# A change to a kernel

A Trainium2 kernel in Tile for eight cores. Each change is traced through the code before it is run; then its result is given, and at the end why.

## The inputs

From the reference program:

~~~python
kernel_name = 'mk_sandwich_d1_jaxref_r4_3f0395'
_drawn_inputs = setup_float32
def setup_float32(seed: int=0):
    np.random.seed(seed)
    _w = jnp.asarray
    def _L0_attn_setup():
        import jax, jax.numpy as jnp
        import numpy as np
        D_MODEL = 256
        N_HEADS = 16
        D_HEAD = D_MODEL // N_HEADS
        SCALE = 1.0 / np.sqrt(D_HEAD).astype(np.float32)
        def _feature_map(x):
            return jax.nn.elu(x) + 1.0
        key = jax.random.key(0)
        ks = jax.random.split(key, 7)
        b, s = (4, 512)
        w = 1.0 / np.sqrt(D_MODEL).astype(np.float32)
        return {'x': jax.random.normal(ks[0], (b, s, D_MODEL), dtype=jnp.float32), 'Wq': jax.random.normal(ks[1], (D_MODEL, D_MODEL), dtype=jnp.float32) * w, 'Wk': jax.random.normal(ks[2], (D_MODEL, D_MODEL), dtype=jnp.float32) * w, 'Wv': jax.random.normal(ks[3], (D_MODEL, D_MODEL), dtype=jnp.float32) * w, 'Wo': jax.random.normal(ks[4], (D_MODEL, D_MODEL), dtype=jnp.float32) * w, 'Wg': jax.random.normal(ks[5], (N_HEADS, D_MODEL), dtype=jnp.float32) * w, 'bg': jax.random.normal(ks[6], (N_HEADS,), dtype=jnp.float32) * 0.02}
    _L0_attn_in = _L0_attn_setup()
    def _L0_ffn_setup():
        import jax, jax.numpy as jnp
        import numpy as np
        EXPERTS = 8
        TOP_K = 2
        def swiglu(x, w1, w2, w3):
            h = x @ w1
            return h * jax.nn.sigmoid(h) * (x @ w2) @ w3
        key = jax.random.key(0)
        ks = jax.random.split(key, 9)
        B, S, D = (4, 512, 256)
        H = 2 * D
        s = 0.02
        x = jax.random.normal(ks[0], (B, S, D), dtype=jnp.float32)
        gate_w = jax.random.normal(ks[1], (D, EXPERTS), dtype=jnp.float32) * s
        ew1 = jax.random.normal(ks[2], (EXPERTS, D, H), dtype=jnp.float32) * s
        ew2 = jax.random.normal(ks[3], (EXPERTS, D, H), dtype=jnp.float32) * s
        ew3 = jax.random.normal(ks[4], (EXPERTS, H, D), dtype=jnp.float32) * s
        sw1 = jax.random.normal(ks[5], (D, H), dtype=jnp.float32) * s
        sw2 = jax.random.normal(ks[6], (D, H), dtype=jnp.float32) * s
        sw3 = jax.random.normal(ks[7], (H, D), dtype=jnp.float32) * s
        return {'x': x, 'gate_w': gate_w, 'ew1': ew1, 'ew2': ew2, 'ew3': ew3, 'sw1': sw1, 'sw2': sw2, 'sw3': sw3}
    _L0_ffn_in = _L0_ffn_setup()
    _d = {'L0_attn_x': _L0_attn_in['x'], 'L0_attn_Wq': _L0_attn_in['Wq'], 'L0_attn_Wk': _L0_attn_in['Wk'], 'L0_attn_Wv': _L0_attn_in['Wv'], 'L0_attn_Wo': _L0_attn_in['Wo'], 'L0_attn_Wg': _L0_attn_in['Wg'], 'L0_attn_bg': _L0_attn_in['bg'], 'L0_ffn_gate_w': _L0_ffn_in['gate_w'], 'L0_ffn_ew1': _L0_ffn_in['ew1'], 'L0_ffn_ew2': _L0_ffn_in['ew2'], 'L0_ffn_ew3': _L0_ffn_in['ew3'], 'L0_ffn_sw1': _L0_ffn_in['sw1'], 'L0_ffn_sw2': _L0_ffn_in['sw2'], 'L0_ffn_sw3': _L0_ffn_in['sw3']}
    _x0 = _d['L0_attn_x']
    _d['L0_attn_x'] = jax.random.normal(jax.random.fold_in(jax.random.key(0), 1), (2, 2048, 256), dtype=_x0.dtype)
    del _x0
    return _d
def setup_float32(seed=0):
    import zlib
    import numpy as np
    out = dict(_drawn_inputs(seed))
    spreads = {}
    factors = {'L0_attn_bg': 2.829}
    for name, (base, spread) in spreads.items():
        noise = np.random.default_rng([zlib.crc32(name.encode()), seed]).standard_normal(out[name].shape)
        drawn = base * np.exp(spread * noise) if base else spread * noise
        out[name] = jnp.asarray(drawn.astype(out[name].dtype))
    for name, factor in factors.items():
        out[name] = (out[name] * factor).astype(out[name].dtype)
    return out
def setup_inputs():
    return {k: jnp.asarray(v).astype(jnp.bfloat16) for k, v in setup_float32(0).items()}
~~~

## The kernel

This version passes the check below. Parts that the changes do not touch are left out, as marked.

~~~python
import concourse.bass as bass
import numpy as np
from concourse import mybir
from concourse.replica_groups import get_cc_xor_peer_info
F32 = mybir.dt.float32
F16 = mybir.dt.float16
BF = mybir.dt.bfloat16
I32 = mybir.dt.int32
ACT = mybir.ActivationFunctionType
ALU = mybir.AluOpType
AX = mybir.AxisListType
NT = 4
# ... lines 13 to 18 stand in the diff
def kernel(tc, ins, outs):
    nc = tc.nc
    out = outs[0]
    groups = [list(range(8))]
    tabnp = np.zeros((8, 6), np.float32)
    for r in range(8):
        for j in range(3):
            tabnp[r, j] = 1.0 if j < r % 4 else 0.0
            tabnp[r, 3 + j] = 1.0 - tabnp[r, j]
    table = nc.inline_tensor(tabnp, name="prefix_mask")
    with (
        tc.tile_pool(name="const", bufs=1) as cst,
        tc.tile_pool(name="big", bufs=1) as big,
        tc.tile_pool(name="work", bufs=2) as wk,
        tc.tile_pool(name="work3", bufs=3) as wk3,
        tc.tile_pool(name="ps", bufs=2, space=bass.MemoryType.PSUM) as ps,
        tc.tile_pool(name="dram", bufs=1, space=bass.MemoryType.DRAM) as dram,
    ):
        x_sb = big.tile([128, NT, 256], BF, name="x_sb")
        xv = ins["L0_attn_x"][:, :, :].rearrange("b (t p) d -> p (b t) d", p=128)
        for h in range(2):
            nc.sync.dma_start(out=x_sb[:, 2 * h:2 * h + 2], in_=xv[:, 2 * h:2 * h + 2])
        wraw = {}
# ... lines 42 to 48 left out
        nc.sync.dma_start(out=bg[:], in_=ins["L0_attn_bg"][:].unsqueeze(0))
        load_w(nc.sync, "Wv")
# ... lines 51 to 55 left out
        pm = cst.tile([128, 6], F32, name="pm")
        nc.sync.dma_start(out=pm[:], in_=table[bass.ds(pid, 1), :].broadcast_to([128, 6]))
        w1a = big.tile([128, NE + 1, 2, 512], BF, name="w1a")
        w2a = big.tile([128, NE + 1, 2, 512], BF, name="w2a")
        w3a = big.tile([128, NE + 1, 4, 256], BF, name="w3a")
        w1s, w2s, w3s = ([w[:, e] for e in range(NE + 1)] for w in (w1a, w2a, w3a))
# ... lines 62 to 66 left out
        for e in range(NE + 1):
# ... lines 68 to 71 left out
            if e < NEARLY:
                load_expert(w1s[e], w2s[e], w3s[e], s1, s2, s3)
            else:
                heldback.append((w1s[e], w2s[e], w3s[e], s1, s2, s3))
# ... lines 76 to 78 left out
        def aff(ap, pattern, base, cm, fill, op=ALU.is_ge):
            nc.gpsimd.affine_select(out=ap, in_=ap, compare_op=op, fill=fill, base=base, pattern=pattern, channel_multiplier=cm)
        batch0 = nc.vector.partition_id() // 4 * 4
        vpad = big.tile([128, NS * 2 * 640], F16, name="vpad", tag="VO")
        vz = vpad[:].bitcast(F32).rearrange("p (b c) -> p b c", c=320)
        trix = cst.tile([128, 64], F16, name="trix")
        mneg = cst.tile([128, 64], F16, name="mneg")
        act1 = cst.tile([1, 2], F32, name="act1")
        nc.gpsimd.memset(act1[:], 0.0)
        nc.scalar.preload_act_table_set("natural_log_exp_and_others")
        idb = cst.tile([128, 128], BF, name="idb")
        nc.gpsimd.memset(idb[:], 1.0)
        aff(idb[:], [[1, 128]], 0, -1, 0.0, ALU.is_equal)
        eps1 = cst.tile([128, 1], F32, name="eps1")
        nc.gpsimd.memset(eps1[:], 1e-5)
        neg1 = cst.tile([128, 1], F32, name="neg1")
        nc.gpsimd.memset(neg1[:], -1.0)
        one1 = cst.tile([128, 1], F32, name="one1")
        nc.gpsimd.memset(one1[:], 1.0)
        negh = cst.tile([128, NT], F32, name="negh")
        nc.gpsimd.memset(negh[:], -0.5)
        ones1 = cst.tile([128, 128], F16, name="ones1")
        nc.gpsimd.memset(ones1[:], 1.0 / 128)
        ones = cst.tile([128, 128], F16, name="ones")
        nc.gpsimd.memset(ones[:], 1.0)
        tri_le = cst.tile([128, 128], F16, name="tri_le")
        nc.gpsimd.memset(tri_le[:], 1.0)
        aff(tri_le[:], [[1, 128]], 0, -1, 0.0)
        tri_gt = cst.tile([128, 128], F16, name="tri_gt")
        nc.gpsimd.memset(tri_gt[:], 1.0)
        aff(tri_gt[:], [[-1, 128]], -1, 1, 0.0)
        nc.gpsimd.memset(tri_gt[64:128, 0:64], 0.0)
        rowe = cst.tile([128, 2], F16, name="rowe")
        nc.gpsimd.memset(rowe[:], 0.0)
        nc.gpsimd.memset(rowe[0:64, 0:1], 1.0)
        nc.gpsimd.memset(rowe[64:128, 1:2], 1.0)
        def warm(n, tag):
            p = ps.tile([128, 4, 128], F32, name="pwarm", tag=tag)
            for _ in range(n):
                nc.tensor.matmul(p[:], lhsT=idb[:], rhs=idb[:].unsqueeze(1).broadcast_to([128, 4, 128]), start=True, stop=True)
        def stats(mv, src):
            st = wk.tile([128, 6], F32, name="st")
            nc.vector.bn_stats(st[:], src)
            nc.vector.bn_aggr(mv, st[:])
        def rstd(mv, n, name):
            rs = big.tile([128, n], F32, name=name)
            nc.vector.tensor_scalar(rs[:], mv[:, :, 1], 1e-5, None, ALU.add)
            nc.gpsimd.tensor_tensor(rs[:], rs[:], negh[:, 0:n], ALU.pow)
            return rs
        def act_rstd(dst, var):
            nc.scalar.activation(dst, var, ACT.Ln, bias=eps1[:])
            nc.scalar.activation(dst, dst, ACT.Exp, scale=-0.5)
        mv = big.tile([128, NT, 2], F32, name="mv1")
        rs = big.tile([128, NT], F32, name="rs1")
        idh = cst.tile([128, 128], F16, name="idh")
        cen = cst.tile([128, 2, 256], BF, name="cen")
        nc.vector.memset(cen[:], -1.0 / 256)
# ... lines 136 to 144 stand in the diff
        def turn(n):
            pt = ps.tile([128, 2, 2, 128], BF, name="pt", tag="mm")
            for m in range(2):
                for k in range(2):
                    nc.tensor.transpose(pt[:, k, m, :], wraw[n][:, m, k * 128:(k + 1) * 128], idb[:])
            pts[n] = pt[:].rearrange("p k m c -> p k (m c)")
            wT[n] = big.tile([128, 2, 256], BF, name="T" + n)
        xn = big.tile([128, NT, 256], F16, name="xn")
        xnT = big.tile([128, 2, 512], F16, name="xnT")
        sts = [big.tile([128, 6], F32, name=f"st1_{t}") for t in range(NT)]
        def ln_stats(t):
            nc.vector.bn_stats(sts[t][:], x_sb[:, t, :])
        def ln_agg(t):
            nc.vector.bn_aggr(mv[:, t, :], sts[t][:])
        def ln_rs(t):
            act_rstd(rs[:, t:t + 2], mv[:, t:t + 2, 1])
        def ln_out(t):
            nc.vector.tensor_scalar(xn[:, t, :], x_sb[:, t, :], mv[:, t, 0:1], rs[:, t:t + 1], ALU.subtract, ALU.mult)
            pt = ps.tile([128, 2, 128], F16, name="ptx", tag="y")
            for k in range(2):
                nc.tensor.transpose(pt[:, k, :], xn[:, t, k * 128:(k + 1) * 128], idh[:])
            nc.scalar.copy(xnT[:, :, t * 128:(t + 1) * 128], pt[:])
        bmask = cst.tile([128, 8, 16], F16, name="bmask")
        nc.gpsimd.memset(bmask[:], 1.0)
        aff(bmask[:], [[-16, 8], [0, 16]], 0, 1, 0.0)
        aff(bmask[:], [[16, 8], [0, 16]], 15, -1, 0.0)
        warm(6, "sc")
        ln_stats(0)
        ln_stats(1)
        ln_agg(0)
        ln_agg(1)
        ln_rs(0)
        ln_stats(2)
        ln_stats(3)
        turn("Wk")
        pg_ = ps.tile([128, 2, 16], BF, name="ptg", tag="y")
        for k in range(2):
            nc.tensor.transpose(pg_[:, k, :], wg_raw[:, k * 128:(k + 1) * 128], idb[0:16, 0:16])
# ... lines 183 to 198 stand in the diff
        nc.vector.tensor_scalar(par[:], par[:], 1.0 / 16, None, ALU.mult)
        gwc = cst.tile([128, 2, 8], F16, name="gwc")
        pgw = ps.tile([128, 8], F32, name="pgw", tag="sc")
        for k in range(2):
            nc.tensor.matmul(pgw[:], lhsT=ones1[:], rhs=gw[:, k, :], start=(k == 0), stop=(k == 1))
        nc.vector.scalar_tensor_tensor(gwc[:], pgw[:].unsqueeze(1).broadcast_to([128, 2, 8]), -0.5, gw[:], ALU.mult, ALU.add)
        sd = big.tile([128, NT], F32, name="sd")
        nc.vector.scalar_tensor_tensor(sd[:], mv[:, :, 1], 1e-5, rs[:], ALU.add, ALU.mult)
        nmx = big.tile([128, 2], F32, name="nmx")
        nc.vector.tensor_scalar(nmx[:], mv[:, 0:2, 0], -1.0, None, ALU.mult)
        hrep = cst.tile([16, 2, 128], F16, name="hrep")
        nc.gpsimd.memset(hrep[:], 1.0)
        aff(hrep[:].rearrange("h f (l i) -> h f l i", i=16), [[-8, 2], [-1, 8], [0, 16]], 0, 1, 0.0, ALU.is_equal)
        decx = big.tile([128, 2, 9], F32, name="decx")
        nc.gpsimd.memset(decx[:], 0.0)
        decz = big.tile([128, 2, 16, 8], F32, name="decz")
        nc.gpsimd.memset(decz[:, :, :, 0:1], 0.0)
        scan1 = cst.tile([128, 2, 9], F32, name="scan1")
        nc.gpsimd.memset(scan1[:], 0.0)
        nc.gpsimd.memset(scan1[:, :, 0:1], 1.0)
        for b in range(0, 16, 4):
            nc.gpsimd.memset(vz[:, b:b + 4, 0:256], 0.0)
        def turn_wo():
            pt = ps.tile([128, 2, 256], F32, name="ptWo", tag="y")
# ... lines 223 to 229 left out
        pz = ps.tile([128, NS, 8], F32, name="pz", tag="arg")
        for e in range(2):
            pr = slice(64 * e, 64 * e + 64)
            nc.tensor.matmul(pz[pr], lhsT=ones[0:1, 0:64], rhs=bge[:, e].unsqueeze(1).broadcast_to([1, NS, 8]), start=True, stop=False,
                             tile_position=(0, 64 * e), skip_group_check=True)
        for c in range(NS):
            for k in range(2):
                for e in range(2):
                    nc.tensor.matmul(pz[64 * e:64 * e + 64, c, :], lhsT=xnT[:, k, c * 64:(c + 1) * 64], rhs=wge[:, k, e], start=False, stop=(k == 1),
                                     tile_position=(0, 64 * e), skip_group_check=True)
        gwo = big.tile([128, 2, 8], F16, name="gwo")
        xl = big.tile([128, 6, 8], F32, name="xl")
        def router_x():
            p = late["pgx"] = ps.tile([128, 6, 8], F32, name="pgx0", tag="y")
            for t in range(NT):
# ... lines 245 to 249 left out
        def router_keep():
            nc.scalar.copy(xl[:], late["pgx"][:])
        def router_scale():
            nc.gpsimd.tensor_copy(gwo[:], xl[:, 4:6, :])
            nc.gpsimd.tensor_mul(xl[:, 0:4, :], xl[:, 0:4, :], sd[:].unsqueeze(2).broadcast_to([128, NT, 8]))
        turn("Wq")
        nc.vector.tensor_scalar(wT["Wq"][:], pts["Wq"], 0.25, None, ALU.mult)
# ... lines 257 to 261 left out
        def feat_mm(n, hf):
            p = feats[n, hf] = ps.tile([128, 512], F32, name="pq", tag="sc")
            nc.tensor.matmul(p[:], lhsT=ones1[:], rhs=ones[:].unsqueeze(1).broadcast_to([128, 4, 128]), start=True, stop=False)
# ... lines 265 to 285 left out
        def makeX(n):
            u, g = divmod(n, 4)
            nc.gpsimd.tensor_mul(X[:, n], trix[:].unsqueeze(1).unsqueeze(1).broadcast_to([128, 2, 4, 64]),
                                 lg2[:, 4 * u:4 * u + 4, :, g].rearrange("p s f -> p f s").unsqueeze(3).broadcast_to([128, 2, 4, 64]))
# ... lines 290 to 295 left out
        nc.vector.tensor_mul(lgE[:], lgv.unsqueeze(3).broadcast_to([128, NS, 8, 2]), rowe[:].unsqueeze(1).unsqueeze(1).broadcast_to([128, NS, 8, 2]))
        pe = ps.tile([128, NS * 8], F32, name="pe", tag="arg")
        nc.tensor.matmul(pe[:], lhsT=tri_gt[:], rhs=lg2[:].rearrange("p s f g -> p (s f g)"), start=True, stop=True)
        pL = ps.tile([16, 512], F32, name="pL", tag="arg")
        for c in range(NS):
            nc.tensor.matmul(pL[:, c * 64:(c + 1) * 64], lhsT=lgE[:, c].rearrange("p q e -> p (q e)"), rhs=trix[:], start=True, stop=True)
# ... lines 302 to 306 left out
        wv = wT["Wv"][:].rearrange("p k (q e j) -> p k e q j", e=2, j=16)
        pvs = []
        for u in range(2):
            p = ps.tile([128, 4, 128], F32, name="pv", tag="mm")
            pvs.append(p)
            for s in range(4):
                c = 4 * u + s
                for e in range(2):
                    for k in range(2):
                        nc.tensor.matmul(p[64 * e:64 * e + 64, s, :], lhsT=xnT[:, k, c * 64:(c + 1) * 64], rhs=wv[:, k, e],
                                         start=(k == 0), stop=(k == 1), tile_position=(0, 64 * e))
        def mask_k(hf, e, act):
# ... lines 319 to 321 left out
            else:
                nc.vector.tensor_scalar(kM[:, hf, :, e, :], src, par[:, e:e + 1], None, ALU.mult)
# ... lines 324 to 334 left out
        def kt_mm(hf, v):
            p = pkts[hf, v] = ps.tile([128, 4, 128], F16, name="pkt", tag="arg")
            for j in range(4):
                nc.tensor.transpose(p[:, j, :], kM[:, hf, 4 * v + j].rearrange("p e c -> p (e c)"), idh[:])
# ... lines 339 to 343 left out
        def decay_v(u):
            nc.vector.tensor_mul(vE[:, 4 * u:4 * u + 4].rearrange("p s q j -> p (s q) j"), pvs[u][:].rearrange("p s (q j) -> p (s q) j", j=16),
                                 E[:, 4 * u:4 * u + 4, :].rearrange("p s q -> p (s q)").unsqueeze(2).broadcast_to([128, 32, 16]))
        def put_v(u, put, es=(0, 1)):
            src = pvs[u][:].rearrange("p s (q j) -> p (s q) j", j=16)
            for e in es:
                pr = slice(64 * e, 64 * e + 64)
                put(vv[pr, u * 32:u * 32 + 32, 16 * e:16 * e + 16], src[pr])
        put_v(0, nc.scalar.copy)
        kt_put(0, 0, nc.scalar.copy)
        kt_put(0, 1, nc.scalar.copy)
        pd = ps.tile([128, 2, NS], F32, name="pd", tag="y")
# ... lines 356 to 369 left out
        def make_eL():
            for hf in range(2):
                eL.append(ps.tile([128, NS, 64], F32, name="eL", tag="mm"))
                nc.tensor.matmul(eL[hf][:], lhsT=hrep[:, hf, :], rhs=eL16[:], start=True, stop=True)
        def keep_eL():
            for hf in range(2):
                nc.scalar.copy(eLs[:, hf, :], eL[hf][:, 4:8, :].rearrange("p s c -> p (s c)"))
# ... lines 377 to 381 left out
        def kv_mm(hf, v):
            if "pS" not in late:
                late["pS"] = ps.tile([128, 2, 16, NS], F32, name="pS", tag="y")
            for j in range(4):
                for g in range(4):
                    s = 4 * v + j
                    nc.tensor.matmul(late["pS"][32 * g:32 * g + 32, hf, :, s], lhsT=kt[:, s, hf, 32 * g:32 * g + 32],
                                     rhs=vE[:, s, 4 * hf + g, :], start=True, stop=True, tile_position=(0, 32 * g))
        def core_scan():
            nc.vector.tensor_tensor_scan(*[v[:].rearrange("p f s -> p (f s)") for v in (dcp, decx, scan1)], 0.0, ALU.mult, ALU.add)
            nc.vector.tensor_copy(send[:, 32:34], dcp[:, :, 8])
        def states():
            nc.vector.tensor_tensor_scan(*[v[:].rearrange("p f j s -> p (f j s)") for v in (sti, decz, late["pS"])], 0.0, ALU.mult, ALU.add)
# ... lines 395 to 399 left out
        def pool_states(u):
            lo, hi = (1, 4) if u == 0 else (4, 8)
            for hf in range(2):
                nc.gpsimd.tensor_mul(spre[:, lo:hi, hf, :].rearrange("p s (h j) -> p s h j", h=8),
                                     sti[:, hf, :, lo - 1:hi - 1].rearrange("p j s -> p s j").unsqueeze(2).broadcast_to([128, hi - lo, 8, 16]),
                                     bmask[:].unsqueeze(1).broadcast_to([128, hi - lo, 8, 16]))
        def core_q(u):
            nc.gpsimd.tensor_mul(qcor[:].rearrange("p f (s c) -> p f s c", c=64)[:, :, 4 * u:4 * u + 4],
                                 qtil[:].rearrange("p f (s c) -> p f s c", c=64)[:, :, 4 * u:4 * u + 4],
                                 dcp[:, :, 4 * u:4 * u + 4].unsqueeze(3).broadcast_to([128, 2, 4, 64]))
# ... lines 410 to 414 left out
        def start_a():
            src = every[:, bass.ds(batch0, 3), :]
            nc.vector.tensor_mul(sa[:].rearrange("p f j c -> p c (f j)"), src[:, :, 0:32], pm[:, 0:3].unsqueeze(2).broadcast_to([128, 3, 32]))
            nc.vector.tensor_mul(dm[:], src[:, 1:3, 32:34], pm[:, 1:3].unsqueeze(2).broadcast_to([128, 2, 2]))
            for f in range(2):
                nc.gpsimd.tensor_add(dz[:, f, :, 1:3], dm[:, :, f].unsqueeze(1).broadcast_to([128, 16, 2]), pm[:, 4:6].unsqueeze(1).broadcast_to([128, 16, 2]))
        def start_b():
            nc.vector.tensor_tensor_scan(*[v[:].rearrange("p f j c -> p (f j c)") for v in (sin, dz, sa)], 0.0, ALU.mult, ALU.add)
        def start_d():
            nc.vector.tensor_mul(sinb[:].rearrange("p f (h j) -> p f h j", h=8), sin[:, :, :, 2].unsqueeze(2).broadcast_to([128, 2, 8, 16]),
                                 bmask[:].unsqueeze(1).broadcast_to([128, 2, 8, 16]))
        A = big.tile([128, 8, 2, 4, 64], F16, name="A", tag="AP")
        x1 = big.tile([128, NT, 256], F16, name="x1")
        yT = big.tile([128, 2, 2, 256], F16, name="yT")
        xn2 = big.tile([128, NT, 256], F16, name="xn2")
        x2T = big.tile([128, 2, 2, 256], F16, name="x2T")
        lgt = big.tile([128, NT, 8], F32, name="lgt")
        pys = {}
        Ds, pscs = {}, {}
        def decay(n):
            pa = ps.tile([128, 512], F32, name="pa", tag="arg")
            nc.tensor.matmul(pa[:], lhsT=tri_gt[:], rhs=X[:, n].rearrange("p f s t -> p (f s t)"), start=True, stop=False)
            nc.tensor.matmul(pa[:], lhsT=idh[:], rhs=mneg[:].unsqueeze(1).broadcast_to([128, 8, 64]), start=False, stop=True)
            D = Ds[n] = wk3.tile([128, 512], F16, name="D")
            nc.scalar.activation(D[:], pa[:], ACT.Exp)
        def scores(n):
            for j in range(2):
                pscs[n + j] = ps.tile([128, 2, 4, 64], F32, name="psc", tag="sc")
            for hf in range(2):
                for s in range(4):
                    for j in range(2):
                        u, g = divmod(n + j, 4)
                        c = u * 4 + s
                        nc.tensor.matmul(pscs[n + j][:, hf, s, :], lhsT=kM[32 * g:32 * g + 32, hf, c].rearrange("p e c -> p (e c)"),
                                         rhs=qT[32 * g:32 * g + 32, hf, c * 64:(c + 1) * 64], start=True, stop=True, tile_position=(32 * g, 0))
        def mul(n):
            nc.vector.tensor_mul(A[:, n].rearrange("p f s t -> p (f s t)"), pscs[n][:].rearrange("p f s t -> p (f s t)"), Ds[n][:])
        def values(n):
            u, g = divmod(n, 4)
            if g == 0:
                pys[u] = ps.tile([128, 2, 256], F32, name="py", tag="y")
            py = pys[u]
            for hf in range(2):
                for s in range(4):
                    c = u * 4 + s
                    nc.tensor.matmul(py[:, hf, s * 64:(s + 1) * 64], lhsT=vrow[:, c, hf, g * 128:(g + 1) * 128], rhs=A[:, n, hf, s, :],
                                     start=(g == 0 and hf == 0 and s == 0), stop=False, skip_group_check=True)
        def inter_sub(u):
            py = pys[u]
            for hf in range(2):
                for s in range(4):
                    c = u * 4 + s
                    if c:
                        nc.tensor.matmul(py[:, hf, s * 64:(s + 1) * 64], lhsT=spre[:, c, hf, :], rhs=qtil[:, hf, c * 64:(c + 1) * 64],
                                         start=False, stop=False, skip_group_check=True)
        def inter_core(u):
            py = pys[u]
            for hf in range(2):
                nc.tensor.matmul(py[:, hf, :], lhsT=sinb[:, hf, :], rhs=qcor[:, hf, u * 256:(u + 1) * 256],
                                 start=False, stop=(hf == 1), skip_group_check=True)
        def take_y(u):
            for t in range(2):
                nc.scalar.copy(yT[:, u, :, t * 128:(t + 1) * 128], pys[u][:, :, t * 128:(t + 1) * 128])
        pos, mvos, rsos, mv2s, rs2s, pgs = {}, {}, {}, {}, {}, {}
        def mid_mm(u):
            if u:
                po = ps.tile([128, 2, 256], F32, name="po", tag="mm")
                pos[u] = [po[:, t, :] for t in range(2)]
            else:
                pos[u] = [ps.tile([128, 256], F32, name=f"po{t}", tag="mm")[:] for t in range(2)]
# ... lines 485 to 487 left out
        def mid_a(u):
            mvo = mvos[u] = big.tile([128, 2, 2], F32, name=f"mvo{u}")
            rso = rsos[u] = big.tile([128, 2], F32, name=f"rso{u}")
            sts = [wk3.tile([128, 6], F32, name="st1") for _ in range(2)]
            for t in range(2):
                nc.vector.bn_stats(sts[t][:], pos[u][t])
            for t in range(2):
                nc.vector.bn_aggr(mvo[:, t, :], sts[t][:])
                if u:
                    nc.vector.tensor_scalar(rso[:, t:t + 1], mvo[:, t, 1:2], 1e-5, None, ALU.add)
# ... lines 498 to 500 left out
        def mid_b(u, ts=(0, 1)):
            for t in ts:
                T = u * 2 + t
                nc.vector.scalar_tensor_tensor(x1[:, T, :], pos[u][t], rsos[u][:, t:t + 1], x_sb[:, T, :], ALU.mult, ALU.add)
        def mid_stats(u):
# ... lines 506 to 513 left out
                mv2s[u] = mv
                return
            mv2 = mv2s[u] = big.tile([128, 2, 2], F32, name=f"mv2{u}")
            sts = [wk3.tile([128, 6], F32, name="st1") for _ in range(2)]
            for t in range(2):
                nc.vector.bn_stats(sts[t][:], x1[:, u * 2 + t, :])
            for t in range(2):
                nc.vector.bn_aggr(mv2[:, t, :], sts[t][:])
            rs2s[u] = rstd(mv2, 2, f"rs2{u}")
        def router(u):
            pg = pgs[u] = ps.tile([128, 2, 8], F32, name="pg", tag="y")
            for t in range(2):
                for k in range(2):
                    nc.tensor.matmul(pg[:, t, :], lhsT=yT[:, u, k, t * 128:(t + 1) * 128], rhs=gwo[:, k, :], start=(k == 0), stop=(k == 1))
        def mid_norm(u):
            for t in range(2):
                T = u * 2 + t
                nc.vector.tensor_scalar(xn2[:, T, :], x1[:, T, :], mv2s[u][:, t, 0:1], rs2s[u][:, t:t + 1], ALU.subtract, ALU.mult)
        def mid_c(u):
            for t in range(2):
                T = u * 2 + t
                pt = ps.tile([128, 2, 128], F16, name="ptx2", tag="mm")
                for k in range(2):
# ... lines 537 to 543 stand in the diff
        def route(u):
            mx = mxs[u] = wk.tile([128, 2, 8], F32, name="mx")
            for t in range(2):
                T = 2 * u + t
                nc.vector.scalar_tensor_tensor(lgt[:, T, :], pgs[u][:, t, :], rsos[u][:, t:t + 1], xl[:, T, :], ALU.mult, ALU.add)
        def route_b(u):
            ts = slice(2 * u, 2 * u + 2)
            mx = mxs[u]
            for t in range(2):
                nc.vector.max(out=mx[:, t, :], in_=lgt[:, 2 * u + t, :])
            ch = chs[u] = wk.tile([128, 2, 8], F16, name="ch")
            nc.vector.tensor_tensor(ch[:], lgt[:, ts, :], mx[:, :, 1:2].broadcast_to([128, 2, 8]), ALU.is_ge)
        def rank(u):
            ch = chs[u]
            pp = pps[u] = ps.tile([128, 3, 8], F32, name="pp", tag="mm")
            nc.tensor.matmul(pp[:, 0, :], lhsT=tri_le[:], rhs=ch[:, 0, :], start=True, stop=True)
            nc.tensor.matmul(pp[:, 1, :], lhsT=tri_le[:], rhs=ch[:, 1, :], start=True, stop=False)
# ... lines 561 to 575 stand in the diff
            top = wk.tile([128, 2, 8], F32, name="top")
            nc.vector.tensor_tensor(top[:], lgt[:, ts, :], mx[:, :, 0:1].broadcast_to([128, 2, 8]), ALU.is_ge)
            d2 = wk.tile([128, 2], F32, name="d2")
            nc.vector.tensor_sub(d2[:], mx[:, :, 1], mx[:, :, 0])
            w1 = wk.tile([128, 2], F32, name="w1t")
            w2 = wk.tile([128, 2], F32, name="w2t")
            nc.gpsimd.tensor_mul(d2[:], d2[:], rs2s[u][:])
            nc.gpsimd.tensor_tensor(d2[:], euler[:], d2[:], ALU.pow)
            nc.gpsimd.tensor_scalar(w1[:], d2[:], 1.0, None, ALU.add)
            nc.gpsimd.tensor_tensor(w1[:], w1[:], mone[:], ALU.pow)
            nc.gpsimd.tensor_mul(w2[:], d2[:], w1[:])
            nc.gpsimd.tensor_sub(w1[:], w1[:], w2[:])
# ... lines 588 to 604 stand in the diff
        hhs, pyes, pocs = {}, {}, {}
        def shared(u, q):
            ph = ps.tile([128, 2, 256], F32, name="ph", tag="arg")
            pu = ps.tile([128, 2, 256], F32, name="pu", tag="sc")
            for w, p in ((w1s[0], ph), (w2s[0], pu)):
                for j in range(2):
                    m = 2 * q + j
                    for k in range(2):
                        nc.tensor.matmul(p[:, j, :], lhsT=w[:, k, m * 128:(m + 1) * 128], rhs=x2T[:, u, k, :], start=(k == 0), stop=(k == 1))
            sg = wk.tile([128, 2, 256], F16, name="sg")
            nc.scalar.activation(sg[:], ph[:], ACT.Silu)
            shs[u, q] = sg, pu
        def shared_mul(u, q):
            sg, pu = shs[u, q]
            nc.vector.tensor_mul(hs[:, u, 2 * q:2 * q + 2, :], sg[:], pu[:])
        shs = {}
        def gather(u, q):
            for k in range(2):
                p = ps.tile([128, 4, CAP], F32, name="pgx", tag="arg")
                for t in range(2):
                    T = 2 * u + t
                    nc.tensor.matmul(p[:], lhsT=xn2[:, T, k * 128:(k + 1) * 128], rhs=P[:, T, 4 * q:4 * q + 4, :], start=(t == 0), stop=(t == 1))
                nc.scalar.copy(xg[:, u, k, 4 * q:4 * q + 4, :], p[:])
        def up_a(u, e):
            ph = ps.tile([128, 4, CAP], F32, name="phe", tag="arg")
            for m in range(4):
                for k in range(2):
                    nc.tensor.matmul(ph[:, m, :], lhsT=w1s[e + 1][:, k, m * 128:(m + 1) * 128], rhs=xg[:, u, k, e, :], start=(k == 0), stop=(k == 1))
            sg = sgs[u, e] = wk3.tile([128, 4, CAP], F16, name="sge")
            nc.scalar.activation(sg[:], ph[:], ACT.Silu)
        def up_b(u, e):
            pu = ps.tile([128, 4, CAP], F32, name="pue", tag="sc")
            for m in range(4):
                for k in range(2):
                    nc.tensor.matmul(pu[:, m, :], lhsT=w2s[e + 1][:, k, m * 128:(m + 1) * 128], rhs=xg[:, u, k, e, :], start=(k == 0), stop=(k == 1))
            hh = hhs[u, e] = wk.tile([128, 4, CAP], F16, name="hhe")
# ... lines 641 to 668 stand in the diff
        def fallback(u):
            with tc.If(cnts[u] > CAP):
                acc = [big.tile([128, 256], F32, name=f"acc{t}") for t in range(2)]
                for t in range(2):
                    nc.vector.memset(acc[t][:], 0.0)
                with tc.For_i(0, NE + 1) as e:
                    we = bass.ds(e, 1)
                    hd = wk.tile([128, 4, 256], F16, name="hd")
                    for q in range(2):
                        ph = ps.tile([128, 2, 256], F32, name="phd", tag="arg")
                        pu = ps.tile([128, 2, 256], F32, name="pud", tag="sc")
                        for w, p in ((w1a, ph), (w2a, pu)):
                            for j in range(2):
                                m = 2 * q + j
                                for k in range(2):
                                    nc.tensor.matmul(p[:, j, :], lhsT=w[:, we, k, m * 128:(m + 1) * 128].squeeze(1), rhs=x2T[:, u, k, :], start=(k == 0), stop=(k == 1))
                        sg = wk.tile([128, 2, 256], F16, name="sg")
                        nc.scalar.activation(sg[:], ph[:], ACT.Silu)
                        nc.vector.tensor_mul(hd[:, 2 * q:2 * q + 2, :], sg[:], pu[:])
                    for t in range(2):
                        T = 2 * u + t
                        pyo = ps.tile([128, 256], F32, name="pyo", tag="y")
                        for m in range(4):
                            nc.tensor.matmul(pyo[:], lhsT=hd[:, m, t * 128:(t + 1) * 128], rhs=w3a[:, we, m, :].squeeze(1), start=(m == 0), stop=(m == 3))
                        nc.vector.scalar_tensor_tensor(acc[t][:], pyo[:], wgt[:, T, we], acc[t][:], ALU.mult, ALU.add)
                for t in range(2):
                    nc.vector.tensor_copy(pocs[u, t][:], acc[t][:])
        fins = {}
        def final_st(u, t):
            mv3 = wk.tile([128, 1, 2], F32, name="mv3")
            st = wk.tile([128, 6], F32, name="st3")
            nc.vector.bn_stats(st[:], pocs[u, t][:])
# ... lines 701 to 710 left out
        def final_a(u, t):
            mv3, rs3 = fins[u, t]
            o = wk.tile([128, 256], F32, name="o")
            nc.vector.tensor_scalar(o[:], pocs[u, t][:], mv3[:, 0, 0:1], None, ALU.subtract)
            fins[u, t] = o, rs3
        def final_b(u, t):
            T = 2 * u + t
            o, rs3 = fins[u, t]
            nc.vector.scalar_tensor_tensor(fin[:, T, :], o[:], rs3[:], x1[:, T, :], ALU.mult, ALU.add)
        ov = out[:, :, :].rearrange("b s d -> (b s) d").rearrange("(r t p) d -> p r t d", r=8, p=128)
        def gather_out(cc, sem, lo, hi):
            allo = late["allo"]
            for arm in tc.SwitchCoreId([mybir.EngineType.Pool], n=256):
                base = arm.logical - arm.logical % 8
# ... lines 725 to 730 left out
                else:
                    cc.wait_entry_barrier(synchronizes=[])
                    n = sum(bin(get_cc_xor_peer_info(base + q, q, node_id_4=slot).peer_dma_mask).count("1") for q in range(1, 8))
                    cc.wait_inc(sem, n, acquire=[allo[:, lo // 2, :, 256 * (lo % 2):256 * (hi - lo + lo % 2)]])
        def store(lo, hi):
            allo = late["allo"]
# ... lines 737 to 745 left out
        nc.scalar.copy(decx[:, :, 1:9], pd[:])
        nc.scalar.copy(decz[:, :, :, 1:8], pd[:, :, 1:8].unsqueeze(2).broadcast_to([128, 2, 16, 7]))
# ... lines 748 to 755 left out
        put_v(1, nc.scalar.copy)
# ... lines 757 to 760 left out
        for w in (w1a, w2a, w3a):
            nc.gpsimd.memset(w[0:1, NEARLY:NE + 1, 0, 0:2], 0.0)
# ... lines 763 to 780 left out
        nc.scalar.copy(wT["Wo"][:], pts["Wo"][:])
# ... lines 782 to 786 left out
        mul(3)
        start_d()
        values(2)
        inter_sub(0)
        values(3)
        inter_core(0)
        take_y(0)
        scores(4)
        mul(4)
        decay(5)
        make_qtil(1)
        mid_mm(0)
        iota1 = cst.tile([128, NE, CAP], F16, name="iota1")
        nc.gpsimd.iota(iota1[:], pattern=[[0, NE], [1, CAP]], base=1, channel_multiplier=0, allow_small_or_imprecise_dtypes=True)
        mid_a(0)
        router(0)
        decay(6); decay(7)
        mul(5)
        values(4)
        route(0)
        mid_b(0, (0,))
        route_b(0)
# ... lines 809 to 816 stand in the diff
        mone = cst.tile([128, 2], F32, name="mone")
        nc.gpsimd.memset(mone[:], -1.0)
        values(5)
        rank(0)
        mid_stats(0)
        onehot(0, 0)
        count(0)
        scores(6)
        nc.scalar.activation(act1[0:1, 1:2], act1[0:1, 0:1], ACT.Silu)
        mid_norm(0)
        warm(4, "arg")
        gather(0, 0)
        mid_c(0)
        mul(6)
        onehot(0, 1)
        values(6)
        mul(7)
        second(0)
        late["allo"] = big.tile([128, 2, 8, 512], BF, name="allo", tag="XY")
        nc.gpsimd.memset(late["allo"][:, :, :, 0:2], 0.0)
        up_a(0, 0)
        up_b(0, 0)
        shared(0, 0)
        gather(0, 1)
        values(7)
        inter_sub(1)
# ... lines 843 to 856 stand in the diff
        mid_b(1)
        up_b(0, 2); up_a(0, 3); down(0, 1)
        with tc.collective(replica_groups=groups, shared_outs=[late["allo"][:]], sems=3) as cc:
            up_b(0, 3)
            route(1); route_b(1)
            mid_stats(1)
            up_a(0, 4)
            down(0, 2)
            up_b(0, 4); up_a(0, 5)
            rank(1)
            count(1)
            second(1)
            down(0, 3)
            mid_norm(1)
            up_b(0, 5)
            onehot(1, 0)
# ... lines 873 to 898 stand in the diff
            up_a(1, 2); down(1, 0)
# ... lines 900 to 917 stand in the diff
            store(0, 2)
            up_a(1, 7); down(1, 5)
            up_b(1, 7)
            load_count(1)
# ... lines 922 to 930 stand in the diff
            final_a(1, 0)
            final_b(1, 0)
            gather_out(cc, cc.sems[1], 2, 3)
            store(2, 3)
            final_st(1, 1)
            final_rs(1, 1)
            final_a(1, 1)
            final_b(1, 1)
            gather_out(cc, cc.sems[2], 3, 4)
            store(3, 4)
        order.__exit__(None, None, None)
~~~

## The check

Each version is built for the chip and then run in the instruction-level simulator with its race detector on. The run must end, and the outputs must be finite and agree with the reference within bounds. A version can fail by a data race, a semaphore race, a deadlock, NaN or inf, wrong values, a read of memory that it has not written, or a refusal by the build. The simulator fills memory that was never written with NaN and refuses most reads of bytes that still belong to an earlier tile. Tile gives a tile its slot at its first write; tiles of one tag take their slots in the order in which the code first writes them, while other ready work may be reordered; a deadlock over slots is found when the kernel is built.

## Change 1, to the kernel above

~~~diff
--- before.py
+++ after.py
@@ -13,6 +13,7 @@
 NE = 8
 NS = 8
 CAP = 96
+PIECES = [[(0, 96, 0, 0)], [(0, 32, 0, 96), (32, 64, 1, 0)], [(0, 64, 1, 64), (64, 32, 2, 0)], [(0, 32, 2, 32), (32, 64, 2, 64)]]
 NEARLY = 3
 def input_shard_spec():
     return {"L0_attn_x": ("core_a", ("core_b", "hbm"), None)}
@@ -136,9 +137,6 @@
         nc.vector.tensor_copy(idh[:], idb[:])
         for m in range(2):
             nc.vector.tensor_scalar(cen[:, m, 128 * m:128 * m + 128], idb[:], 1.0 / 256, None, ALU.subtract)
-        nc.vector.tensor_copy(trix[0:64, :], tri_le[0:64, 0:64])
-        nc.vector.tensor_copy(trix[64:128, :], tri_le[64:128, 64:128])
-        nc.vector.tensor_scalar(mneg[:], trix[:], 30000.0, -30000.0, ALU.mult, ALU.add)
         wT = {}
         pts = {}
         late = {}
@@ -183,16 +181,19 @@
         wgT = big.tile([128, 2, 16], BF, name="wgT")
         nc.scalar.copy(wgT[:], pg_[:])
         warm(1, "sc")
-        turn("Wv")
         ln_agg(2)
         ln_agg(3)
         ln_rs(2)
         ln_out(0)
         ln_out(1)
+        turn("Wv")
         ln_out(2)
         ln_out(3)
         nc.vector.tensor_copy(wT["Wk"][:], pts["Wk"])
         nc.vector.tensor_copy(wT["Wv"][:], pts["Wv"])
+        nc.vector.tensor_copy(trix[0:64, :], tri_le[0:64, 0:64])
+        nc.vector.tensor_copy(trix[64:128, :], tri_le[64:128, 64:128])
+        nc.vector.tensor_scalar(mneg[:], trix[:], 30000.0, -30000.0, ALU.mult, ALU.add)
         par = cst.tile([128, 2], F32, name="par")
         for e in range(2):
             nc.vector.reduce_sum(out=par[:, e:e + 1], in_=bmask[:].rearrange("p (g e) i -> p e g i", e=2)[:, e], axis=AX.XY)
@@ -537,7 +538,7 @@
                     nc.tensor.transpose(pt[:, k, :], xn2[:, T, k * 128:(k + 1) * 128], idh[:])
                 nc.scalar.copy(x2T[:, u, :, t * 128:(t + 1) * 128], pt[:])
         P = big.tile([128, NT, NE, CAP], F16, name="P")
-        pw = big.tile([128, NT, 2, NE], F16, name="pw")
+        pw = big.tile([128, 2, 4, 2, 2, 2], F16, name="pw")
         wgt = big.tile([128, NT, 1 + NE], F32, name="wgt")
         cints = {}
         mxs, chs, pps, posms = {}, {}, {}, {}
@@ -561,15 +562,15 @@
             nc.tensor.matmul(pp[:, 1, :], lhsT=ones[:], rhs=ch[:, 0, :], start=False, stop=True)
             for t in range(2):
                 nc.tensor.matmul(pp[:, 2, :], lhsT=ones[:], rhs=ch[:, t, :], start=(t == 0), stop=(t == 1))
-            posms[u] = pw[:, 2 * u:2 * u + 2, 0]
-            nc.vector.tensor_mul(posms[u], pp[:, 0:2, :], ch[:])
+            posms[u] = pw[:, u, :, :, :, 0].rearrange("p e q t -> p t q e")
+            nc.vector.tensor_mul(posms[u], pp[:, 0:2, :].rearrange("p t (q e) -> p t q e", q=2), ch[:].rearrange("p t (q e) -> p t q e", q=2))
         def count(u):
             cints[u] = big.tile([1, 1], I32, name=f"cint{u}")
             nc.vector.reduce_max(out=cints[u][:], in_=pps[u][0:1, 2, :], axis=AX.X)
         def onehot(u, q):
             es = slice(4 * q, 4 * q + 4)
             for t in range(2):
-                nc.vector.tensor_tensor(P[:, 2 * u + t, es], iota1[:, es], posms[u][:, t, es].unsqueeze(2).broadcast_to([128, 4, CAP]), ALU.is_equal)
+                nc.vector.tensor_tensor(P[:, 2 * u + t, es], iota1[:, es], posms[u][:, t, q].unsqueeze(2).broadcast_to([128, 4, CAP]), ALU.is_equal)
         def second(u):
             ts = slice(2 * u, 2 * u + 2)
             mx = mxs[u]
@@ -588,17 +589,22 @@
             nc.gpsimd.tensor_mul(top[:], top[:], w1[:].unsqueeze(2).broadcast_to([128, 2, 8]))
             nc.gpsimd.tensor_mul(wgt[:, ts, 1:9], chs[u][:], w2[:].unsqueeze(2).broadcast_to([128, 2, 8]))
             nc.gpsimd.tensor_add(wgt[:, ts, 1:9], wgt[:, ts, 1:9], top[:])
-            nc.gpsimd.tensor_copy(pw[:, ts, 1], wgt[:, ts, 1:9])
+            nc.gpsimd.tensor_copy(pw[:, u, :, :, :, 1].rearrange("p e q t -> p t q e"), wgt[:, ts, 1:9].rearrange("p t (q e) -> p t q e", q=2))
         bcs = {}
         def spread(u):
             p = ps.tile([32, 128], F16, name="ppw", tag="mm")
-            nc.tensor.transpose(p[:], pw[:, 2 * u:2 * u + 2].rearrange("p t k e -> p (t k e)"), idh[:])
+            nc.tensor.transpose(p[:], pw[:, u].rearrange("p e q t k -> p (e q t k)"), idh[:])
             rows = wk.tile([32, 128], F16, name="pwrows")
             nc.scalar.copy(rows[:], p[:])
             d = dram.tile([1, 32 * 128], F16, name=f"pwd{u}")
             nc.sync.dma_start(out=d[:, :].rearrange("o (r c) -> (o r) c", c=128), in_=rows[:])
-            bcs[u] = big.tile([CAP, 2, 2, NE, 128], F16, name="bc", tag="bc")
-            nc.sync.dma_start(out=bcs[u][:].rearrange("p t k e c -> p (t k e c)"), in_=d[0:1, :].broadcast_to([CAP, 32 * 128]))
+            bcs[u] = big.tile([128, 3, 2, 2, 2, 128], F16, name="bc", tag="bc")
+            for e in range(4):
+                for _, n, b, p0 in PIECES[e]:
+                    if e < 3 or p0 == 32:
+                        n = n if e < 3 else 96
+                        nc.sync.dma_start(out=bcs[u][p0:p0 + n, b].rearrange("p q t k c -> p (q t k c)"),
+                                          in_=d[0:1, e * 1024:(e + 1) * 1024].broadcast_to([n, 1024]))
         hs = big.tile([128, 2, 4, 256], F16, name="hs")
         xg = big.tile([128, 2, 2, NE, CAP], F16, name="xg")
         fin = big.tile([128, NT, 256], BF, name="fin")
@@ -641,28 +647,38 @@
             nc.vector.tensor_mul(hh[:], sgs[u, e][:], pu[:])
         sgs = {}
         def down(u, e):
-            if e % 2 == 0 or u and e > 5:
-                pyes[u] = ps.tile([CAP, 2, 256], F32, name="pye", tag="y")
-            py = pyes[u]
+            q, e4 = divmod(e, 4)
+            apart = u and e > 4
+            for _, _, b, p0 in PIECES[e4]:
+                B = 3 * q + b
+                if p0 == 0:
+                    if B % 2 == 0 or apart:
+                        p = ps.tile([128, 2, 256], F32, name="pye", tag="y")
+                        pyes[u, B], pyes[u, B + 1] = p[:, 0], p[:, 1]
             for m in range(4):
-                nc.tensor.matmul(py[:, e % 2, :], lhsT=hhs[u, e][:, m, :], rhs=w3s[e + 1][:, m, :], start=(m == 0), stop=(m == 3))
-            if u and e > 5:
-                (nc.scalar.copy if e == 6 else nc.vector.tensor_copy)(late["ys"][:, u, e, :], py[:, e % 2, :])
-            elif e % 2:
-                nc.scalar.copy(late["ys"][:, u, e - 1:e + 1, :], py[:])
-        def scatter_t(u, t, q):
-            es = slice(4 * q, 4 * q + 4)
-            PT = late["PT"][:, 2 * u + t, es].rearrange("p e c -> p (e c)")
-            nc.vector.tensor_scalar(PT, bcs[u][:, t, 0, es].rearrange("p e c -> p (e c)"), slot1[:], None, ALU.is_equal)
-            nc.gpsimd.tensor_mul(PT, PT, bcs[u][:, t, 1, es].rearrange("p e c -> p (e c)"))
+                for s0, n, b, p0 in PIECES[e4]:
+                    nc.tensor.matmul(pyes[u, 3 * q + b][p0:p0 + n, :], lhsT=hhs[u, e][:, m, s0:s0 + n], rhs=w3s[e + 1][:, m, :], start=(m == 0), stop=(m == 3),
+                                     tile_position=(0, p0))
+            if e4:
+                B = 3 * q + e4 - 1
+                if u and e > 5:
+                    (nc.vector.tensor_copy if e == 7 else nc.scalar.copy)(late["ys"][:, u, B, :], pyes[u, B])
+                elif B % 2:
+                    nc.scalar.copy(late["ys"][:, u, B - 1, :], pyes[u, B - 1])
+                    nc.scalar.copy(late["ys"][:, u, B, :], pyes[u, B])
+        def scatter_t(u, b):
+            PT = late["PT"][:, u, b].rearrange("p q t c -> p (q t) c")
+            bc = bcs[u][:, b].rearrange("p q t k c -> p (q t) k c")
+            nc.vector.tensor_scalar(PT, bc[:, :, 0], slot1[:, b:b + 1], None, ALU.is_equal)
+            nc.gpsimd.tensor_mul(PT, PT, bc[:, :, 1])
         def combine_shared(u, ts):
             for t in ts:
                 p = pocs[u, t] = ps.tile([128, 256], F32, name="poc", tag="mm")
                 for m in range(4):
                     nc.tensor.matmul(p[:], lhsT=hs[:, u, m, t * 128:(t + 1) * 128], rhs=w3s[0][:, m, :], start=(m == 0), stop=False)
-        def combine(u, t, es):
-            for e in es:
-                nc.tensor.matmul(pocs[u, t][:], lhsT=late["PT"][:, 2 * u + t, e, :], rhs=late["ys"][:, u, e, :], start=False, stop=(e == NE - 1))
+        def combine(u, t):
+            for b in range(6):
+                nc.tensor.matmul(pocs[u, t][:], lhsT=late["PT"][:, u, b % 3, b // 3, t, :], rhs=late["ys"][:, u, b, :], start=False, stop=(b == 5))
         def load_count(u):
             cnts[u] = nc.values_load(cints[u][:], min_val=0, max_val=256)
         cnts = {}
@@ -809,8 +825,13 @@
         mid_b(0, (1,))
         pool_states(1)
         core_q(1)
-        slot1 = cst.tile([CAP, 1], F32, name="slot1")
-        nc.gpsimd.iota(slot1[:], pattern=[[0, 1]], base=1, channel_multiplier=1, allow_small_or_imprecise_dtypes=True)
+        slot1 = cst.tile([128, 3], F32, name="slot1")
+        nc.gpsimd.iota(slot1[:], pattern=[[128, 3]], base=1, channel_multiplier=1, allow_small_or_imprecise_dtypes=True)
+        slot0 = cst.tile([128, 3], F32, name="slot0")
+        nc.gpsimd.memset(slot0[:], -288.0)
+        for e in (3, 2, 1):
+            aff(slot0[:], [[128, 3]], -CAP * e, 1, -96.0 * (e - 1))
+        nc.gpsimd.tensor_add(slot1[:], slot1[:], slot0[:])
         euler = cst.tile([128, 2], F32, name="euler")
         nc.gpsimd.memset(euler[:], float(np.e))
         nc.gpsimd.memset(wgt[:, :, 0:1], 1.0)
@@ -843,14 +864,14 @@
         inter_core(1)
         take_y(1)
         shared_mul(0, 0)
-        late["ys"] = big.tile([CAP, 2, NE, 256], F16, name="ys", tag="VO")
+        late["ys"] = big.tile([128, 2, 6, 256], F16, name="ys", tag="VO")
         up_a(0, 1)
         mid_mm(1)
         router(1)
         mid_a(1)
         up_b(0, 1)
         shared(0, 1)
-        late["PT"] = big.tile([CAP, NT, NE, 128], F16, name="PT", tag="AP")
+        late["PT"] = big.tile([128, 2, 3, 2, 2, 128], F16, name="PT", tag="AP")
         shared_mul(0, 1)
         up_a(0, 2); down(0, 0)
         spread(0)
@@ -873,26 +894,25 @@
             up_a(0, 6)
             down(0, 4)
             mid_c(1)
+            up_b(0, 6)
             onehot(1, 1)
-            scatter_t(0, 0, 0)
-            up_b(0, 6)
-            scatter_t(0, 0, 1)
+            scatter_t(0, 0)
+            down(0, 5)
+            scatter_t(0, 1)
             shared(1, 0); shared_mul(1, 0)
-            down(0, 5)
             load_count(0)
             up_a(0, 7)
             down(0, 6)
             up_b(0, 7)
-            scatter_t(0, 1, 0)
+            scatter_t(0, 2)
             shared(1, 1); shared_mul(1, 1)
             spread(1)
             down(0, 7)
-            scatter_t(0, 1, 1)
             gather(1, 0)
             combine_shared(0, (0,))
             gather(1, 1)
             combine_shared(0, (1,))
-            combine(0, 0, range(NE)); combine(0, 1, range(NE))
+            combine(0, 0); combine(0, 1)
             fallback(0)
             up_a(1, 0); up_b(1, 0); up_a(1, 1); up_b(1, 1)
             final_st(0, 0)
@@ -900,18 +920,17 @@
             final_st(0, 1); final_rs(0, 0)
             up_b(1, 2); up_a(1, 3); down(1, 1)
             final_rs(0, 1)
-            scatter_t(1, 0, 0)
+            scatter_t(1, 0)
             up_b(1, 3)
             final_a(0, 0)
             up_a(1, 4); down(1, 2)
             final_a(0, 1)
             up_b(1, 4); up_a(1, 5); down(1, 3)
-            scatter_t(1, 0, 1)
+            scatter_t(1, 1)
             up_b(1, 5)
             final_b(0, 0)
             up_a(1, 6); down(1, 4)
-            scatter_t(1, 1, 0)
-            scatter_t(1, 1, 1)
+            scatter_t(1, 2)
             up_b(1, 6)
             final_b(0, 1)
             gather_out(cc, cc.sems[0], 0, 2)
@@ -922,9 +941,9 @@
             combine_shared(1, (0,))
             down(1, 6)
             down(1, 7)
-            combine(1, 0, range(NE))
+            combine(1, 0)
             combine_shared(1, (1,))
-            combine(1, 1, range(NE))
+            combine(1, 1)
             fallback(1)
             nc.scalar.preload_act_table_set("natural_log_exp_and_others")
             final_st(1, 0); final_rs(1, 0)
~~~

### Trace

1. The diff, in order.
 - `PIECES`: (slot start, rows, block, partition) for four experts packed into three 128-row blocks.
 - `trix`/`mneg` writes and `turn("Wv")` (tag "mm") move later.
 - `pw` becomes [128, u, e, q, t, k]. `posms`, `onehot`, `second` and `spread` follow it.
 - `bc` becomes [128,3,2,2,2,128], filled by several DMAs.
 - `down` writes pieces into shared "y" banks, and its evacuation changes.
 - `scatter_t` and `combine` go by block. `slot1` is [128,3], with a new `slot0`.
 - `ys` is [128,2,6,256] under "VO" and `PT` is [128,2,3,2,2,128] under "AP".
 - The calls are reordered.

2. Does anything read `trix` or `mneg` before the new place? The readers are `makeX`, the `pL` matmuls and `decay`, all after the `par` lines. Between the old and new places stand only warm, layer norm and turns. `tri_le` is filled earlier. Closed.

3. `turn("Wv")` after `ln_out(1)`: "mm" has two slots, Wk holds one and Wv takes the second. `ptx` uses "y", so the LN transposes do not need an "mm" slot. `wT["Wv"]` and `pts["Wv"]` exist before their copy. Nothing cyclic.

4. `pw` strides in elements: u 32, e 8, q 4, t 2, k 1. `pw[:, u, :, :, :, 0].rearrange("p e q t -> p t q e")` gives [128,2,2,4], matching `pp` and `ch` split as "p t (q e)", so global expert = 4q+e. That is three free dims per operand. `pp` is the single PSUM input, which VectorE may take. `posms[u][:, t, q]` is [128,4], broadcast to [128,4,96], matching `P[:, 2u+t, es]`. `second` fills k=1 for the same indices on GpSimd, SBUF only. All 32 columns of one u are thus written before `spread(u)`, which follows `second(u)` in both cases.

5. `spread`: transposed row = e*8+q*4+t*2+k, so the 1024 values at e*1024 are (q t k c) of e. The DMAs: e=0 rows 0-95 of block 0; e=1 rows 96-127 of block 0 and 0-63 of block 1; e=2 rows 64-127 of block 1 and 0-31 of block 2; e=3 only where `p0 == 32`, n=96, rows 32-127 of block 2. Every row of the three blocks is covered exactly once. A DMA may start at any partition here, and shapes are [n,1024] on both sides. The read of `d` after its write is a tile dependency that Tile turns into a semaphore wait.

6. Does `bcs[1]` overwrite `bcs[0]` too early? Tag "bc" has one slot. `scatter_t(0, 2)`, the last reader, now precedes `spread(1)`, so the new DMAs wait for its release and nothing before them waits on them. Closed.

7. `slot1`: iota gives 1+p+128b. `slot0` starts at -288. The e=3 select keeps g=p+128b>=288, else -192; e=2 keeps g>=192, else -96; e=1 keeps g>=96, else -0.0. Trials: g=95 gives 96; g=96 gives 97-96=1; g=200 gives 201-192=9; g=383 gives 384-288=96. `PIECES` agrees: e=1 slot 32 sits at g=128, e=2 slot 64 at g=256, e=3 slot 32 at g=320. All these are GpSimd ops on the same partitions.

8. `down`, u=0. e=0: B=0, p0=0, a new tile with `pyes[0,0]=p[:,0]`, `pyes[0,1]=p[:,1]`, one 2 KiB bank. e=1 writes B=0 at partition 96 and B=1 at 0-63. e4=1 makes B=0: no copy. e=2 writes B=1 at 64-127 and allocates B=2; the copies of B=0 and 1 follow. e=3 completes B=2. e=4 has B=3, odd, and uses `p[:,1]` of that tile. e=5 writes B=3 at 96 and allocates B=4; 2 and 3 are copied. e=6 fills B=4 and starts B=5 in the same bank. e=7 finishes B=5 and both are copied. Each copied block has all 128 rows written.

9. u=1: e=5 has `apart`, and B=4 allocates anyway. e=6: B=5 allocates a separate tile, overriding `pyes[1,5]`; B=4 is copied by ScalarE. e=7 writes `pyes[1,5]` and VectorE copies it. `pyes[1,6]` is never used.

10. Do interleaved starts destroy open sums? At m=0 of e=1, the start flags hit one bank, partitions 96-127 and 0-63. The Trainium skill's PSUM page states that first_mm clears only the bank times the written quadrants, and groups in different quadrants are independent. Quadrant 3 and quadrants 0-1 are disjoint. For e=3: quadrant 1, and 2-3. For u=0, e=6: B=4 in quadrants 2-3, B=5 in quadrant 0. For e=2: B=1 in quadrants 2-3, B=2 in another tile. Starting B=1 in quadrants 0-1 clears bits where B=0 is already finished; its data stays. No sum is broken.

11. Are the tile positions legal? Column starts 0, 32, 64, 96 with widths 96, 32, 64; 64, 32; 32, 64 equal the output's start partition, as the TensorE page demands. All pieces use row 0 with K=128, so no two row tiles meet in a bank. The group check is not printed; no two open groups share a quadrant, which leaves only a residual doubt.

12. "y" slots: before `down(0,0)` come py1 and pg(1). The B=0 tile takes the slot freed by `take_y(1)`; B=2, in `down(0,2)`, needs pg(1), whose reader `route(1)` is written earlier. B=4 in `down(0,5)` needs the first tile, copied after `down(0,2)`. In u=1, B=5 at e=6 takes the slot of the B=2/3 tile, copied at e=5, while B=4 holds the other. No matmul waits for a later copy.

13. `hhe` has two slots: `up_b(0,6)` takes that of hh4, read by the earlier `down(0,4)`; hh5 remains for `down(0,5)`. `sge` has three. Vector's `scatter_t` waits only on the `spread` DMAs and slot1. No cycle.

14. `scatter_t`: [128,4,128] on both sides, (q t) merges with stride 256 in `bc`. `combine` takes `PT[:, u, b%3, b//3, t]`, and `ys` block b=3q+block, so q=b//3 matches. All six are written by `down(u,7)`, before `combine`; start comes from `combine_shared`, stop at b=5.

15. Space: `bc` falls from 8192 to 6144 bytes, `PT` and `ys` to 6144 each within tags set by `A` (8192) and `vpad` (20480). `PT`'s first write follows the last values, and so does `ys`'s. Growth is a few bytes of constants.

16. Forecast: a pass. The riskiest access is the piecewise accumulation of two blocks in one bank; the disjoint quadrants in `PIECES` close it. The left-over risk lies in the group check.

Verdict before the run: it passes the check (chance of passing: 80 in 100).

### Result

The version passed the check.

## Why change 1 passed

A near version deadlocked:

~~~text
concourse.bass_interp.DeadlockException: Deadlock detected!
Tile pye_1114 (needed by I-1116, InstMatmult from kernel.py::656) is waiting for a slot of tag 'y' of pool 'ps' (bufs=2); all of that tag's slots are held by pg_1019, pye_1072.
If the tiles on a line above must be live at the same time, raise bufs= for their tag or give some of them another tag.
Core 0, ins I-1117, InstMatmult from kernel.py::656 deadlocked waiting for instruction I-1116, InstMatmult from kernel.py::656 to start in instruction I-1117
Core 0, ins I-1118, InstMatmult from kernel.py::656 deadlocked waiting for instruction I-1117, InstMatmult from kernel.py::656 to start in instruction I-1118
[cut]
~~~

From that version to this one:

~~~diff
--- before.py
+++ after.py
@@ -649,13 +649,22 @@
         def down(u, e):
             q, e4 = divmod(e, 4)
+            apart = u and e > 4
             for _, _, b, p0 in PIECES[e4]:
+                B = 3 * q + b
                 if p0 == 0:
-                    pyes[u, b] = ps.tile([128, 256], F32, name="pye", tag="y")
+                    if B % 2 == 0 or apart:
+                        p = ps.tile([128, 2, 256], F32, name="pye", tag="y")
+                        pyes[u, B], pyes[u, B + 1] = p[:, 0], p[:, 1]
             for m in range(4):
                 for s0, n, b, p0 in PIECES[e4]:
-                    nc.tensor.matmul(pyes[u, b][p0:p0 + n, :], lhsT=hhs[u, e][:, m, s0:s0 + n], rhs=w3s[e + 1][:, m, :], start=(m == 0), stop=(m == 3),
+                    nc.tensor.matmul(pyes[u, 3 * q + b][p0:p0 + n, :], lhsT=hhs[u, e][:, m, s0:s0 + n], rhs=w3s[e + 1][:, m, :], start=(m == 0), stop=(m == 3),
                                      tile_position=(0, p0))
             if e4:
-                (nc.vector.tensor_copy if u and e == 7 else nc.scalar.copy)(late["ys"][:, u, 3 * q + e4 - 1, :], pyes[u, e4 - 1][:])
+                B = 3 * q + e4 - 1
+                if u and e > 5:
+                    (nc.vector.tensor_copy if e == 7 else nc.scalar.copy)(late["ys"][:, u, B, :], pyes[u, B])
+                elif B % 2:
+                    nc.scalar.copy(late["ys"][:, u, B - 1, :], pyes[u, B - 1])
+                    nc.scalar.copy(late["ys"][:, u, B, :], pyes[u, B])
         def scatter_t(u, b):
             PT = late["PT"][:, u, b].rearrange("p q t c -> p (q t) c")
~~~

The most fragile place is the count of "y" slots in `down`. Pool `ps` gives that tag two. When `down(0, 1)` runs, `pg` from `router(1)` still holds one: its reader `route(1)` is written after `down(0, 1)` and `up_b(0, 3)`. Block 0 holds the other: `PIECES[1]` puts its last 32 rows in `down(0, 1)` itself.

The near version opened a fresh [128, 256] tile whenever `p0 == 0`, so `down(0, 1)` needed a third slot for block 1. The message shows this: `pye_1114` waits, with `pg_1019` and `pye_1072` holding. Likely these are block 1, `pg` of `router(1)` and block 0. In the `m` loop block 0's remaining matmuls come after block 1's first, so block 0 could not be copied out. `route(1)` likely stood on VectorE behind the multiply of `up_b(0, 3)`, whose matmuls queue behind the stuck one.

The passing lines `if B % 2 == 0 or apart:` and `pyes[u, B], pyes[u, B + 1] = p[:, 0], p[:, 1]` let block 1 use the second half of the bank opened in `down(0, 0)`. The next slot is asked for in `down(0, 2)`, after `route(1)`. Sharing is sound by the Trainium skill's PSUM page: a start flag clears bits, not data, per bank and quadrant, and open groups never share a quadrant.

The trace in hindsight. The forecast was right. Step 12 decided it: it counted the "y" holders and placed `route(1)` before `down(0, 2)`. It did not say that `down(0, 1)` survives only because step 8's pairing asks for no slot there, which is what the near version broke.

Step 2 is false in "stand only warm, layer norm and turns": the `bmask` fills, the `wgT` copy and the `wT` copies stand there as well; none reads `trix`. Step 13's "waits only on the `spread` DMAs and slot1" is also too narrow: the first write of `PT`, in `scatter_t(0, 0)`, waits as well for the slot of tag "AP" that `A` held, last read by `values(7)`. That read is written earlier, so no cycle follows. The other counts recompute: 6144 bytes each for `bc`, `PT` and `ys`, ranks 96, 1, 9, 96, and the quadrants of step 10.

The pass settles step 11's doubt about the group check. It settles nothing about the chip.

To carry over. When packed blocks straddle experts, count the tag's live tiles at each first write, including a tile whose last matmuls come in the same call and an unrelated tile whose reader is written later.
